# A change to a kernel

A Trainium2 kernel in raw Bass for eight cores. Each change is traced through the code before it is run; then its result is given, and at the end why.

## The inputs

From the reference program:

~~~python
kernel_name = 'mk_recurrent_d1_jaxref_2048_e0c6b1'
~~~

The reference program's inputs, by name, type and shape, before any split over the cores:

~~~text
L0_attn_feat_patch: float32 [8, 2048, 2048]
L0_attn_ln_w: float32 [2048]
L0_attn_ln_b: float32 [2048]
L0_attn_in_proj_W: float32 [96, 2048]
L0_attn_conv_w: float32 [96, 1, 3]
L0_attn_conv_b: float32 [96]
L0_attn_x_proj_W: float32 [38, 96]
L0_attn_dt_proj_W: float32 [96, 6]
L0_attn_dt_proj_b: float32 [96]
L0_attn_A_log: float32 [96, 16]
L0_attn_D_param: float32 [96]
L0_attn_out_proj_W: float32 [2048, 96]
L0_ffn_w1: float32 [5632, 2048]
L0_ffn_w2: float32 [2048, 5632]
L0_ffn_w3: float32 [5632, 2048]
~~~

## The kernel

This version passes the check below. Parts that the changes do not touch are left out, as marked.

~~~python
import numpy as np
from contextlib import ExitStack
import concourse.bass as bass
import concourse.mybir as mybir
from concourse.bass_utils import run_bass_kernel_spmd
F32 = mybir.dt.float32
BF16 = mybir.dt.bfloat16
I16 = mybir.dt.int16
F8 = mybir.dt.float8e4
AF = mybir.ActivationFunctionType
ALU = mybir.AluOpType
AXX = mybir.AxisListType.X
L = 2048
C = 2048
H = 5632
D = 96
NST = 16
RK = 6
EPS = 1e-5
NT = L // 128
NCC = C // 128
HB = 512
NHB = H // HB
NK2 = H // 128
EARLY = 5
WN = float(H * C)
NX = 5
NSTG = 4
HP = H // 4
HL = L // 2
NB = 6
NG = 8
UNITS = [("a", hb, t) for hb in range(EARLY) for t in range(NT)]
# ... lines 34 to 38 left out
U3 = len(UNITS)
for _hb in range(EARLY, NHB):
    for _t in range(NT):
        UNITS += [("a", _hb, _t), ("b", _hb, _t)]
NU = len(UNITS)
UI = {u: i for i, u in enumerate(UNITS)}
AORD = {u: i for i, u in enumerate([x for x in UNITS if x[0] == "a"])}
BORD = {u: i for i, u in enumerate([x for x in UNITS if x[0] == "b"])}
UB = [x for x in UNITS if x[0] == "b"]
NEARLY = EARLY * NT
REP = 8
def gslot_a(j):
    return j if j < NEARLY else NEARLY + j
def gslot_b(k):
    return NEARLY + k
def nstore(g):
    return g // NG if g < NEARLY else g // NG - 1
def nload(g):
    return (g - NEARLY) // NG
WBLK = [("1", hb) for hb in range(EARLY)] + [("3", hb) for hb in W3EARLY]
for _hb in range(EARLY, NHB):
    WBLK += [("1", _hb), ("3", _hb)]
WIDX = {b: i for i, b in enumerate(WBLK)}
def units_of(b):
    return [UI[("a" if b[0] == "1" else "b", b[1], t)] for t in range(NT)]
FIRST_U = {min(units_of(b)): b for b in WBLK}
END_U = {b: max(units_of(b)) for b in WBLK}
PRO = [[] for _ in range(NT)]
AFTER = [[] for _ in range(NU)]
PIECES = []
def _put(where, piece):
    PIECES.append(piece)
    where.append(len(PIECES) - 1)
_m1 = [("m", "1", b, q) for b in range(1, NHB) for q in range(4)]
for _t in range(1, NT - 1):
    for _ in range((_t * 33) // 14 - ((_t - 1) * 33) // 14):
        _put(PRO[_t], _m1.pop(0))
TAIL = []
# ... lines 77 to 90 left out
    elif _u in _pick:
# ... lines 92 to 103 left out
for _hb in range(EARLY, NHB):
    _q = [("q", m, _hb + 1, q) for m in "13" for q in range(4)] if _hb + 1 < NHB else []
    for _t in range(NT):
        _w = AFTER[UI[("b", _hb, _t)]]
        if _q and _t in (0, 1, 3, 4, 6, 7, 9, 10):
# ... lines 109 to 114 left out
            _n = 1 if _t >= 1 and len(_q2) > (30 if _hb == NHB - 3 else 15) else 0
            for _ in range(_n):
                _put(_w, _q2.pop(0))
        elif 1 <= _t <= 8:
            for _ in range(2):
                if _q2:
                    _put(_w, _q2.pop(0))
# ... lines 122 to 125 left out
NP = len(PIECES)
PASS_DONE = {}
QORD = {}
MPASS = {}
_n = 0
for _t in range(NT):
# ... lines 132 to 138 left out
VSUM = {p: i for i, p in enumerate(p for p in TAIL if PIECES[p][0] == "v")}
# ... lines 140 to 160 left out
PASS_END = _n
NQ = len(QORD)
QPIECE = {PIECES[p][1:]: p for p in QORD}
N_AT = 12
N_WQ = 2
N_SP = 17
QX_DIR = list(range(N_AT + N_SP, NK2))
QX_SPL = list(range(N_AT + N_WQ, N_AT + N_SP))
SPILL = list(range(N_AT, N_AT + N_SP))
SPILL_P = {QPIECE[("2", k, 0)]: k for k in SPILL}
SPILL_SLOT = {s: [p for p in SPILL_P if p % NSTG == s] for s in range(NSTG)}
def qx_home(k):
    if k in QX_DIR:
        i = k - QX_DIR[0]
        return i // 2, i % 2
    i = len(QX_DIR) + k - QX_SPL[0]
    return i // 2, i % 2
U_SPL, U_DU, U_BC0 = 20, 26, 34
U_SC0, SCD = 84, 5
SCAN_AT = {U_SC0 + SCD * s: s for s in range(2 * NST)}
EXP_AT = {}
# ... lines 182 to 186 left out
def build_core_program():
    nc = bass.Bass("TRN2", target_bir_lowering=False)
    dr = {}
    def din(name, shp, dt=F32, kind="ExternalInput"):
        dr[name] = nc.dram_tensor(name, list(shp), dt, kind=kind).ap()
# ... lines 192 to 207 left out
    din("h_scr", (L, H), kind="Internal")
    din("a_scr", (EARLY, NT, 128, HB), kind="Internal")
    din("w2q_scr", (NK2, 128, C), F8, kind="Internal")
    din("bc_scr", (REP, 2 * NST + 1, L), kind="Internal")
    wsrc = {"1": dr["w1B"], "3": dr["w3B"]}
    es = ExitStack()
    SB = lambda n, shp, dt=F32: es.enter_context(nc.sbuf_tensor(n, list(shp), dt))
    SEM = lambda n: es.enter_context(nc.semaphore(n))
    qx = SB("qx", (128, NT * C), BF16)
    wq = SB("wq", (128, 4 * 8192), F8)
    stg = SB("stg", (128, NSTG * 2048))
    i16 = SB("i16", (128, 2 * 2048), I16)
    sh = SB("sh", (128, 6 * HB))
    yb = SB("yb", (D, L))
    at = SB("at", (128, 46 * 256))
# ... lines 223 to 236 left out
    hsd = SB("hsd", (128, NT))
# ... lines 238 to 248 left out
    WS = {"1": 0, "3": 1, "2": 2}
# ... lines 250 to 255 left out
    def mcol(p):
        kind, m, b, q = PIECES[p]
        i = MC0[m] + (b if m == "2" else 4 * b + q)
        return mtmp[:, i:i + 1]
# ... lines 260 to 275 left out
    wqf = wq[:].bitcast(F32)
    zT = lambda t: wqf[:, (t % 4) * 2048:(t % 4 + 1) * 2048].rearrange(
        "p (a b) -> p a b", b=128)
    qb = lambda t: sh[:, (t % 3) * 1024:(t % 3 + 1) * 1024].bitcast(I16)
    qbb = lambda t: sh[:, (t % 3) * 1024:(t % 3 + 1) * 1024].bitcast(BF16)
    stg_s = lambda p: stg[:, (p % NSTG) * 2048:(p % NSTG + 1) * 2048]
    stg8 = lambda p: stg_s(p)[:, 0:512].bitcast(F8)
    i16_s = lambda n: i16[:, (n % 2) * 2048:(n % 2 + 1) * 2048]
    wq_s = lambda b: wq[:, (WIDX[b] % 4) * 8192:(WIDX[b] % 4 + 1) * 8192]
    KB = 256
    gs = lambda g: (sh[:, (g % NG) * HB:(g % NG + 1) * HB] if g % NG < 6
                    else (at[:, 44 * KB:46 * KB], sh2[:])[g % NG - 6])
# ... lines 288 to 293 left out
    half = lambda s: slice((s % 2) * HL, (s % 2 + 1) * HL)
    bcd_sb = at[0:2 * NST + RK, 8 * KB:16 * KB]
    ucv = at[0:D, 32 * KB:40 * KB]
    at8 = at[:].bitcast(F8)
    at2 = at[:].bitcast(BF16)
    wq2 = wq[:].bitcast(BF16)
    HT = [at2[:, 0:NK2 * 128], wq2[:, 8192:8192 + NK2 * 128]]
    outproj_sb = at[0:D, 11 * KB:19 * KB]
    qx8 = qx[:].bitcast(F8)
    def w2c(k):
        if k < N_AT:
            return at8[:, 19 * 1024 + k * 2048:19 * 1024 + (k + 1) * 2048]
        if k < N_AT + N_WQ:
            i = k - N_AT
            return wq[:, 27 * 1024 + i * 2048:27 * 1024 + (i + 1) * 2048]
        s, i = qx_home(k)
        return qx8[:, s * 4096 + i * 2048:s * 4096 + (i + 1) * 2048]
    xo = lambda t: wqf[:, (t % 2) * 2048:(t % 2 + 1) * 2048]
    gg = lambda v: sh[:, (v % 3) * HB:(v % 3 + 1) * HB]
    rr = lambda v: sh[:, (3 + v % 3) * HB:(4 + v % 3) * HB]
    ps = [es.enter_context(nc.psum_tensor(f"ps{i}", [128, 512], F32)) for i in range(8)]
    bank = lambda i: ps[i % NB]
    s_cst = SEM("s_cst")
    s_xf = [SEM(f"s_xf{i}") for i in range(NX)]
    s_x = [SEM(f"s_x{i}") for i in range(NX)]
    s_stg = [SEM(f"s_stg{i}") for i in range(NSTG)]
# ... lines 320 to 333 left out
    s_pc = SEM("s_pc")
# ... lines 335 to 337 left out
    s_thr = SEM("s_thr")
    s_q2 = SEM("s_q2")
    s_w2s = [SEM(f"s_w2s{i}") for i in range(NSTG)]
    s_mm = SEM("s_mm")
# ... lines 342 to 344 left out
    s_gs = [SEM(f"s_gs{i}") for i in range(NG)]
# ... lines 346 to 359 left out
    s_ya = SEM("s_ya")
    s_hc = SEM("s_hc")
    s_ht = [SEM(f"s_ht{i}") for i in range(2)]
    s_op = SEM("s_op")
    s_w2l = SEM("s_w2l")
    s_mf = SEM("s_mf")
    s_po = SEM("s_po")
    s_g = SEM("s_g")
    s_ev = SEM("s_ev")
    s_xo = [SEM(f"s_xo{i}") for i in range(2)]
    s_o = [SEM(f"s_o{i}") for i in range(2)]
    NCST = 10
    def bank_wait(eng, i):
        k = i - NB
        if k < 0:
            return
        if k >= NU:
            eng.wait_ge(s_g, k - NU + 1)
        elif UNITS[k][0] == "a":
            eng.wait_ge(s_ea, AORD[UNITS[k]] + 1)
        else:
            eng.wait_ge(s_eb, BORD[UNITS[k]] + 1)
    blk_ctx = nc.Block("main")
    blk = blk_ctx.__enter__()
    @blk.sync
    def _(sy):
        def first_x(t):
            sy.dma_start(out=xt(t), in_=dr["x"][t * 128:(t + 1) * 128, :]
                         ).then_inc(s_xf[t], 16)
        for t in range(NX):
            first_x(t)
        def slot_wait(o):
            if o in VSUM:
                sy.wait_ge(s_vs, VSUM[o] + 1)
            elif o in SPILL_P:
                sy.wait_ge(s_w2s[o % NSTG], 16 * (SPILL_SLOT[o % NSTG].index(o) + 1))
            elif o < NP:
                sy.wait_ge(s_pc, PASS_DONE[o])
            else:
                sy.wait_ge(s_pc, PASS_END + (o - NP) + 1)
        def load_piece(p):
            kind, m, b, q = PIECES[p]
            if p >= NSTG:
                slot_wait(p - NSTG)
            src = dr["w2T"][b] if m == "2" else wsrc[m][b, q]
            sy.dma_start(out=stg_s(p), in_=src).then_inc(s_stg[p % NSTG], 16)
        def load_h(t, j):
            n = 4 * t + j
            p = NP + n
            slot_wait(p - NSTG)
            if j == 0:
                g = gslot_b(BORD[("b", NHB - 1, t)])
                sy.wait_ge(s_gs[g % NG], 16 * (nstore(g) + 1))
            sy.dma_start(out=stg_s(p)[:, 0:HP],
                         in_=dr["h_scr"][t * 128:(t + 1) * 128, j * HP:(j + 1) * HP]
                         ).then_inc(s_stg[p % NSTG], 16)
        def turn_h(t, j):
            n = 4 * t + j
            sy.wait_ge(s_q2, NQ + n + 1)
            if t >= 2 and j == 0:
                sy.wait_ge(s_mf, 4 * (t - 2) + 4)
            sy.dma_start_transpose(
                out=HT[t % 2][:, j * HP:(j + 1) * HP]
                .rearrange("p (a b) -> p a b", b=128),
                in_=i16_s(NQ + n)[:, 0:HP].bitcast(BF16)
            ).then_inc(s_ht[n % 2], 16)
        def load_x(t):
            if t >= 2:
                sy.wait_ge(s_o[t % 2], 64 * (t // 2))
            sy.dma_start(out=xo(t), in_=dr["x"][t * 128:(t + 1) * 128, :]
                         ).then_inc(s_xo[t % 2], 16)
        for t in range(NT):
            for p in PRO[t]:
                load_piece(p)
            if t == 0:
                sy.dma_start(out=inproj_sb, in_=dr["inprojT"][:]).then_inc(s_cst, 16)
                for src, dst in (("lnw", lnw_sb), ("lnb", lnb_sb),
                                 ("Alog", A_sb[:]), ("Dp", Dp_c),
# ... lines 438 to 443 left out
        for u in range(NU):
            for p in AFTER[u]:
                load_piece(p)
            kind, hb, t = UNITS[u]
            if u == U3 + 112:
                sy.wait_ge(s_ya, 2 * NST)
                sy.dma_start(out=outproj_sb, in_=dr["outprojT"][:]).then_inc(s_op, 16)
            if kind == "b" and hb == NHB - 1 and t >= 8:
                if t == 8:
                    for j in range(4):
                        load_h(0, j)
                if t >= 9:
                    turn_h((t - 9) // 4, (t - 9) % 4)
                if 9 <= t <= 12:
                    load_h(1, t - 9)
        turn_h(1, 3)
        sy.wait_ge(s_mm, NU)
        load_x(0)
        for j in range(4):
            load_h(2, j)
        for t in range(NT):
            if t + 1 < NT:
                load_x(t + 1)
            if t >= 1 and t + 1 < NT:
                for j in range(4):
                    turn_h(t + 1, j)
                    if t + 2 < NT:
                        load_h(t + 2, j)
        for i in range(2):
            sy.wait_ge(s_o[i], 64 * (NT // 2))
    @blk.gpsimd
    def _(g):
# ... lines 476 to 493 left out
        def load_bc(s):
            n = s // 2
            if s == 0:
                g.wait_ge(s_bcs, 16 * REP)
                g.wait_ge(s_du, 1)
            if s >= 2:
                g.wait_ge(s_yp, s - 1)
                g.wait_ge(s_ya, s - 1)
            g.dma_start(out=Bn(s), in_=dr["bc_scr"][:, n:n + 1, half(s)]
                        .to_broadcast([REP, D // REP, HL])).then_inc(s_bl[s % 2], 16)
            g.dma_start(out=Cn(s), in_=dr["bc_scr"][:, NST + n:NST + n + 1, half(s)]
                        .to_broadcast([REP, D // REP, HL])).then_inc(s_cl[s % 2], 16)
        def add_y(s):
            g.wait_ge(s_yp, s + 1)
            g.tensor_tensor(yb[:, half(s)], yb[:, half(s)], Cn(s), ALU.add
                            ).then_inc(s_ya, 1)
        for u in range(NU):
# ... lines 511 to 530 left out
            if u >= 2:
                for p in AFTER[u - 2]:
                    if p in SPILL_P:
                        g.wait_ge(s_q2, QORD[p] + 1)
                        g.dma_start(out=dr["w2q_scr"][SPILL_P[p]], in_=stg8(p)
                                    ).then_inc(s_w2s[p % NSTG], 16)
            if kind == "b" and hb == NHB - 1 and t == 0:
                for i in range(NSTG):
                    g.wait_ge(s_w2s[i], 16 * len(SPILL_SLOT[i]))
                for k in range(N_AT, N_AT + N_WQ):
                    g.dma_start(out=w2c(k), in_=dr["w2q_scr"][k]).then_inc(s_w2l, 16)
            if kind == "b" and hb == NHB - 1:
                g.wait_ge(s_mm, u + 1)
                for k in QX_SPL:
                    if qx_home(k)[0] == t:
                        g.dma_start(out=w2c(k), in_=dr["w2q_scr"][k]
                                    ).then_inc(s_w2l, 16)
        for v in range(4 * NT):
            t, cb = v // 4, v % 4
            g.wait_ge(s_ev, v + 1)
            g.dma_start(out=dr["out"][t * 128:(t + 1) * 128, cb * 512:(cb + 1) * 512],
                        in_=xo(t)[:, cb * 512:(cb + 1) * 512]).then_inc(s_o[t % 2], 16)
    @blk.tensor
    def _(pe):
        def in_proj(t):
            g, o = t // 4, (t % 4) * 128
            pe.wait_ge(s_fold, 1)
            if t % 4 == 0 and g >= 2:
                pe.wait_ge(s_ipe, g - 1)
            pe.wait_ge(s_zev, 4 * t + 4)
            for c in range(NCC):
                ins = pe.matmul(ps[6 + g % 2][0:D, o:o + 128],
                                inproj_sb[:, c * D:(c + 1) * D], zT(t)[:, c, :],
                                start=(c == 0), stop=(c == NCC - 1))
            ins.then_inc(s_ip, 1)
        def turn_q(t):
            pe.wait_ge(s_qb, t + 1)
            for b in range(2):
                if t >= 1:
                    pe.wait_ge(s_qev, 2 * (t - 1) + b + 1)
                bk = ps[4 + b][:].bitcast(BF16)
                for c in range(8):
                    ins = pe.transpose(bk[:, c * 128:(c + 1) * 128],
                                       qbb(t)[:, (8 * b + c) * 128:(8 * b + c + 1) * 128],
                                       identb)
                ins.then_inc(s_qt, 1)
# ... lines 577 to 601 left out
        def mean_total(i, m, b):
            pe.wait_ge(s_msum, i)
            pe.matmul(ps[b][:, 0:1], onesm[:], wcol(m), start=True, stop=True
                      ).then_inc(s_mtot, 1)
        def delta_in(j):
            pe.matmul(ps[4 + j][0:D, :], dtT_sb[2 * NST:2 * NST + RK, :],
                      bcd_sb[2 * NST:2 * NST + RK, j * 512:(j + 1) * 512],
                      start=True, stop=True).then_inc(s_pj, 1)
# ... lines 610 to 632 left out
        for u in range(NB, NU):
# ... lines 634 to 636 left out
            for c in range(NCC):
                if u in FIRST_U and c % 4 == 0:
                    pe.wait_ge(s_q2, QORD[QPIECE[(m, hb, c // 4)]] + 1)
                ins = pe.matmul(bank(u)[:], qx[:, t * C + c * 128:t * C + (c + 1) * 128],
                                wq_s((m, hb))[:, c * HB:(c + 1) * HB],
                                start=(c == 0), stop=(c == NCC - 1))
            ins.then_inc(s_mm, 1)
            if u == U_FIN3:
                mean_total(2, "3", 6)
            if u == U_TOT2:
                mean_total(3, "2", 6)
        pe.wait_ge(s_op, 16)
        pe.wait_ge(s_ya, 2 * NST)
        for v in range(4 * NT):
            t, cb = v // 4, v % 4
            cols = slice(cb * 512, (cb + 1) * 512)
            if v >= 2:
                pe.wait_ge(s_ev, v - 1)
            else:
                pe.wait_ge(s_thr, 3)
            pe.matmul(ps[6 + v % 2][:], yb[:, t * 128:(t + 1) * 128], outproj_sb[:, cols],
                      start=True, stop=True).then_inc(s_po, 1)
            bank_wait(pe, NU + v)
            if cb == 0:
                for i in range(2):
                    pe.wait_ge(s_ht[i], 16 * (2 * t + 2))
            if v == 0:
                pe.wait_ge(s_q2, NQ)
                pe.wait_ge(s_w2l, 16 * N_SP)
            for k in range(NK2):
                ins = pe.matmul(bank(NU + v)[:], HT[t % 2][:, k * 128:(k + 1) * 128],
                                w2c(k)[:, cols], start=(k == 0), stop=(k == NK2 - 1))
            ins.then_inc(s_mf, 1)
    @blk.vector
    def _(v):
        def x_stats(t):
            b6 = bst[:, (t % 2) * 24:(t % 2 + 1) * 24]
            if t < NX:
                v.wait_ge(s_xf[t], 16)
            else:
                v.wait_ge(s_x[t % NX], 16 * (t // NX))
            for i in range(4):
                v.bn_stats(b6[:, 6 * i:6 * i + 6], xt(t)[:, i * 512:(i + 1) * 512])
            v.drain()
            v.bn_aggr(mv[:, 2 * t:2 * t + 2], b6).then_inc(s_st, 1)
# ... lines 682 to 704 left out
        def ip_out(g):
            v.wait_ge(s_ip, 4 * g + 4)
            v.tensor_single_scalar(xin[:, g * 512:(g + 1) * 512], ps[6 + g % 2][0:D, :],
                                   bvec_c, ALU.add).then_inc(s_ipe, 1)
# ... lines 709 to 723 left out
        def mean_sum(m):
            v.drain()
            v.wait_ge(s_pc, MPASS[m])
            v.tensor_reduce(wcol(m), mtmp[:, MC0[m]:MC1[m]], AXX, ALU.add
                            ).then_inc(s_msum, 1)
        def mean_scale(i, m):
            v.wait_ge(s_mtot, i)
            v.tensor_scalar(winv(m), ps[3 if m == "1" else 6][:, 0:1], 1.0 / WN, EPS, ALU.mult, ALU.max)
            v.drain()
            if m == "2":
                v.tensor_single_scalar(w2h_c, winv(m), 1.0 / 127.0, ALU.mult)
            else:
                v.tensor_single_scalar((sx1 if m == "1" else sx3)[:], sxi[:], winv(m),
                                       ALU.mult)
            v.reciprocal(wscale(m), winv(m))
            v.drain()
            v.tensor_copy(th[:, 10:11], wscale(m)).then_inc(s_thr, 1)
        def dual_sum(p):
            v.wait_ge(s_stg[p % NSTG], 16 * (p // NSTG + 1))
            src = stg_s(p)[:, 0:1024] if p == D1[-1] else stg_s(p)
            v.tensor_reduce(mcol(p), src, AXX, ALU.add, apply_absolute_value=True)
        def clip_piece(p):
# ... lines 746 to 748 left out
            if m == "2":
                dst = stg8(p) if p in SPILL_P else w2c(b)
                if b == 0:
                    v.wait_ge(s_ya, 2 * NST)
                if b in QX_DIR:
                    v.wait_ge(s_mm, UI[("b", NHB - 1, qx_home(b)[0])] + 1)
            else:
                dst = wq_s((m, b))[:, q * 2048:(q + 1) * 2048]
                i = WIDX[(m, b)]
# ... lines 758 to 763 left out
        def h_scale(t):
            c1 = slice(t, t + 1)
            mx = hst[:, t:t + 1]
            v.drain()
            v.tensor_reduce(mx, hmx[:, t * NHB:(t + 1) * NHB], AXX, ALU.max)
            v.drain()
            v.tensor_scalar(mx, mx, sx3[:, c1], EPS, ALU.mult, ALU.max)
            v.drain()
            v.reciprocal(hst[:, NT + t:NT + t + 1], mx)
            v.tensor_single_scalar(hsd[:, c1], mx, w2h_c, ALU.mult)
            v.drain()
            v.tensor_scalar(hsq[:, c1], hst[:, NT + t:NT + t + 1], sx3[:, c1], 127.0,
                            ALU.mult, ALU.mult).then_inc(s_hc, 1)
        def h_cast(n):
            v.wait_ge(s_pc, PASS_END + n + 1)
            pc = i16_s(NQ + n)[:, 0:HP]
            v.tensor_copy(pc.bitcast(BF16), pc).then_inc(s_q2, 1)
        def tail_sum(p):
            v.wait_ge(s_stg[p % NSTG], 16 * (p // NSTG + 1))
            v.tensor_reduce(mcol(p), stg_s(p), AXX, ALU.add, apply_absolute_value=True
                            ).then_inc(s_vs, 1)
        def bcd_out(j):
            v.wait_ge(s_pj, j + 1)
            v.tensor_copy(bcd_sb[:, j * 512:(j + 1) * 512], ps[j][0:2 * NST + RK, :]
                          ).then_inc(s_pje, 1)
        def delta_out(j):
            v.wait_ge(s_pj, 4 + j + 1)
            v.tensor_single_scalar(spt[:, j * 512:(j + 1) * 512], ps[4 + j][0:D, :],
                                   dtb_c, ALU.add).then_inc(s_pje, 1)
# ... lines 793 to 822 left out
        for u in range(NU):
            kind, hb, t = UNITS[u]
            if kind == "b":
# ... lines 826 to 836 left out
                v.tensor_reduce(hmx[:, t * NHB + hb:t * NHB + hb + 1], gs(g), AXX, ALU.max,
                                apply_absolute_value=True).then_inc(s_hm, 1)
                if hb == NHB - 1:
                    h_scale(t)
                    if t >= 10:
                        h_cast(t - 10)
            if u >= 2:
                for p in AFTER[u - 2]:
                    if PIECES[p][0] == "q":
# ... lines 846 to 876 left out
                    v.tensor_copy(carry_c, Bn(s)[:, HL - 1:HL])
                v.wait_ge(s_cl[s % 2], 16 * (s // 2 + 1))
                v.tensor_tensor(Cn(s), Bn(s), Cn(s), ALU.mult).then_inc(s_yp, 1)
        for n in (6, 7):
            h_cast(n)
        for w in range(4 * NT):
            t, cb = w // 4, w % 4
            c1 = slice(t, t + 1)
            cols = slice(cb * 512, (cb + 1) * 512)
            if cb == 0:
                v.wait_ge(s_xo[t % 2], 16 * (t // 2 + 1))
            if w == 0:
                for i in range(NG):
                    v.wait_ge(s_gs[i], 16 * (len(range(i, NEARLY + NT * NHB, NG)) - 1))
            v.tensor_scalar(rr(w), xo(t)[:, cols], mv[:, 2 * t:2 * t + 1], r1c(t),
                            ALU.subtract, ALU.mult)
            v.wait_ge(s_po, w + 1)
            v.drain()
            v.tensor_tensor(rr(w), ps[6 + w % 2][:], rr(w), ALU.add)
            v.drain()
            v.wait_ge(s_g, w + 1)
            v.tensor_tensor(rr(w), rr(w), gg(w), ALU.mult)
            v.drain()
            v.tensor_tensor(xo(t)[:, cols], rr(w), xo(t)[:, cols], ALU.add).then_inc(s_ev, 1)
            if 1 <= t < NT - 1 and cb in (0, 1):
                for j in (2 * cb, 2 * cb + 1):
                    h_cast(4 * (t + 1) + j)
    @blk.scalar
    def _(sc):
        sc.preload_act_table_set("sqrt_and_others")
        sc.wait_ge(s_gset, 1)
        def x_roots(t):
            va = mv[:, 2 * t + 1:2 * t + 2]
            sc.wait_ge(s_st, t + 1)
            sc.activation(stds[:, 2 * t:2 * t + 1], va, AF.Sqrt, bias=eps_c)
            sc.activation(stds[:, 2 * t + 1:2 * t + 2], va, AF.Sqrt, scale=1.0 + EPS,
                          bias=eps2_c).then_inc(s_sq, 1)
        def z_out(t):
            for b in range(4):
                sc.wait_ge(s_zt, 4 * t + b + 1)
                if t >= 4 and b == 0:
                    sc.wait_ge(s_ip, t - 3)
                sc.activation(zT(t)[:, 4 * b:4 * b + 4, :],
                              ps[b][:].rearrange("p (a b) -> p a b", b=128), AF.Copy
                              ).then_inc(s_zev, 1)
        def q_out(t):
            for b in range(2):
                sc.wait_ge(s_qt, 2 * t + b + 1)
                sc.activation(qx[:, t * C + b * 1024:t * C + (b + 1) * 1024],
                              ps[4 + b][:].bitcast(BF16), AF.Copy).then_inc(s_qev, 1)
        def sum_piece(p):
            sc.wait_ge(s_stg[p % NSTG], 16 * (p // NSTG + 1))
            sc.activation(stg_s(p), stg_s(p), AF.Abs, accum_out=mcol(p)).then_inc(s_pc, 1)
        def scale_piece(p):
            n = QORD[p]
            sc.wait_ge(s_stg[p % NSTG], 16 * (p // NSTG + 1))
            if n >= 2:
                sc.wait_ge(s_q2, n - 1)
            sc.activation(i16_s(n), stg_s(p), AF.Copy, scale=wscale(PIECES[p][1])
                          ).then_inc(s_pc, 1)
        def h_piece(n):
            t = n // 4
            p = NP + n
            sc.wait_ge(s_stg[p % NSTG], 16 * (p // NSTG + 1))
            if n % 4 == 0:
                sc.wait_ge(s_hc, t + 1)
            if n >= 2:
                sc.wait_ge(s_ht[n % 2], 16 * ((n - 2) // 2 + 1))
            else:
                sc.wait_ge(s_q2, NQ - 1 + n)
            sc.activation(i16_s(NQ + n)[:, 0:HP], stg_s(p)[:, 0:HP], AF.Copy,
                          scale=hsq[:, t:t + 1]).then_inc(s_pc, 1)
        def load_gate(k):
            kind, hb, t = UB[k]
            g = gslot_b(k)
            sc.wait_ge(s_gs[g % NG], 16 * nstore(g))
            sc.dma_start(out=gs(g), in_=dr["a_scr"][hb, t]
                         ).then_inc(s_al[g % NG], 16)
        def store_h(k):
            kind, hb, t = UB[k]
            g = gslot_b(k)
            sc.wait_ge(s_hm, k + 1)
            sc.dma_start(out=dr["h_scr"][t * 128:(t + 1) * 128, hb * HB:(hb + 1) * HB],
                         in_=gs(g)).then_inc(s_gs[g % NG], 16)
# ... lines 961 to 980 left out
        sc.activation(i16_s(1).bitcast(BF16), stg_s(p), AF.Abs, accum_out=mcol(p)
                      ).then_inc(s_pc, 1)
# ... lines 983 to 991 left out
        def pass_piece(p):
            if PIECES[p][0] == "m":
                sum_piece(p)
            elif PIECES[p][0] == "q":
                if PIECES[p][1] == "2":
                    sc.wait_ge(s_thr, 3)
                scale_piece(p)
        sc.wait_ge(s_pje, 8)
        sc.activation(delta, spt, AF.Relu, scale=0.001)
# ... lines 1001 to 1005 left out
        for u in range(NU):
# ... lines 1007 to 1051 left out
                sc.activation(A_sb[:], A_sb[:], AF.Copy, scale=-1.0)
                sc.activation(spt, spt, AF.Ln, bias=one_c).then_inc(s_sp, 1)
                sc.preload_act_table_set("silu_and_others")
            if kind == "b" and hb == NHB - 1 and t >= 9:
                h_piece(t - 9)
        store_h(NT * NHB - 1)
        h_piece(7)
        for w in range(4 * NT):
            t, cb = w // 4, w % 4
            sc.wait_ge(s_mf, w + 1)
            if w == 0:
                for i in range(NG):
                    sc.wait_ge(s_gs[i], 16 * (len(range(i, NEARLY + NT * NHB, NG)) - 1))
            if w >= 3:
                sc.wait_ge(s_ev, w - 2)
            sc.activation(gg(w), bank(NU + w)[:], AF.Silu, scale=hsd[:, t:t + 1]
                          ).then_inc(s_g, 1)
            if 1 <= t < NT - 1 and cb in (0, 1):
                for j in (2 * cb, 2 * cb + 1):
                    h_piece(4 * (t + 1) + j)
    blk_ctx.__exit__(None, None, None)
    es.close()
    return nc
_PROG_CACHE = {}
def _get_prog():
    if "nc" not in _PROG_CACHE:
        _PROG_CACHE["nc"] = build_core_program()
    return _PROG_CACHE["nc"]
# ... lines 1080 to 1085 left out
    def blocks(w):
        w = f32(w).reshape(NHB, HB, 4, 4, 128).transpose(0, 2, 4, 3, 1)
        return np.ascontiguousarray(w).reshape(NHB, 4, 128, 4 * HB)
# ... lines 1089 to 1115 left out
~~~

## The check

Each version is built for the chip and then run in the instruction-level simulator with its race detector on. The run must end, and the outputs must be finite and agree with the reference within bounds. A version can fail by a data race, a semaphore race, a deadlock, NaN or inf, wrong values, a read of memory that it has not written, or a refusal by the build. The simulator fills memory that was never written with NaN and refuses most reads of bytes that still belong to an earlier tile.

## Change 1, to the kernel above

~~~diff
--- before.py
+++ after.py
@@ -7,6 +7,7 @@
 BF16 = mybir.dt.bfloat16
 I16 = mybir.dt.int16
 F8 = mybir.dt.float8e4
+F16 = mybir.dt.float16
 AF = mybir.ActivationFunctionType
 ALU = mybir.AluOpType
 AXX = mybir.AxisListType.X
@@ -115,7 +116,7 @@
             _n = 1 if _t >= 1 and len(_q2) > (30 if _hb == NHB - 3 else 15) else 0
             for _ in range(_n):
                 _put(_w, _q2.pop(0))
-        elif 1 <= _t <= 8:
+        elif _t <= 7:
             for _ in range(2):
                 if _q2:
                     _put(_w, _q2.pop(0))
@@ -161,20 +162,26 @@
 PASS_END = _n
 NQ = len(QORD)
 QPIECE = {PIECES[p][1:]: p for p in QORD}
-N_AT = 12
-N_WQ = 2
-N_SP = 17
-QX_DIR = list(range(N_AT + N_SP, NK2))
-QX_SPL = list(range(N_AT + N_WQ, N_AT + N_SP))
-SPILL = list(range(N_AT, N_AT + N_SP))
-SPILL_P = {QPIECE[("2", k, 0)]: k for k in SPILL}
+KH = NK2 // 2
+QH = KH // 2
+SPILL_P = {QPIECE[("2", k, 0)]: k for k in range(KH, NK2)}
 SPILL_SLOT = {s: [p for p in SPILL_P if p % NSTG == s] for s in range(NSTG)}
-def qx_home(k):
-    if k in QX_DIR:
-        i = k - QX_DIR[0]
-        return i // 2, i % 2
-    i = len(QX_DIR) + k - QX_SPL[0]
-    return i // 2, i % 2
+N_RB = KH - 2
+NP2 = NT // 2
+NQD = 2 * NP2
+P1, P6, P2, P7, P5, P3, P4 = range(1, 8)
+W_U2, W_11, W_U3, W_U4, W_22, W_12, W_21 = range(1, 8)
+LASTREAD = {P6: W_U2, P2: W_11, P7: W_U3, P5: W_22, P3: W_12, P4: W_21}
+NM1 = 7 * NQD
+NPS = 8
+def m_read(m):
+    return 7 * (m // 7) + LASTREAD[m % 7 + 1]
+def pair_done(P):
+    return 14 * (P + 1) if P < NP2 else NM1 + 8 * (P - NP2 + 1)
+def h_tile(n):
+    t = (n % (2 * NT)) // 2
+    return t, (n // (2 * NT)) * KH * 128 + (n % 2) * HP
+NHP = 4 * NT
 U_SPL, U_DU, U_BC0 = 20, 26, 34
 U_SC0, SCD = 84, 5
 SCAN_AT = {U_SC0 + SCD * s: s for s in range(2 * NST)}
@@ -208,6 +215,7 @@
     din("h_scr", (L, H), kind="Internal")
     din("a_scr", (EARLY, NT, 128, HB), kind="Internal")
     din("w2q_scr", (NK2, 128, C), F8, kind="Internal")
+    din("part_scr", (L, C), kind="Internal")
     din("bc_scr", (REP, 2 * NST + 1, L), kind="Internal")
     wsrc = {"1": dr["w1B"], "3": dr["w3B"]}
     es = ExitStack()
@@ -279,6 +287,7 @@
     qb = lambda t: sh[:, (t % 3) * 1024:(t % 3 + 1) * 1024].bitcast(I16)
     qbb = lambda t: sh[:, (t % 3) * 1024:(t % 3 + 1) * 1024].bitcast(BF16)
     stg_s = lambda p: stg[:, (p % NSTG) * 2048:(p % NSTG + 1) * 2048]
+    hst_s = lambda n: stg[:, (n % 2) * 2048:(n % 2) * 2048 + HP]
     stg8 = lambda p: stg_s(p)[:, 0:512].bitcast(F8)
     i16_s = lambda n: i16[:, (n % 2) * 2048:(n % 2 + 1) * 2048]
     wq_s = lambda b: wq[:, (WIDX[b] % 4) * 8192:(WIDX[b] % 4 + 1) * 8192]
@@ -297,20 +306,42 @@
     at8 = at[:].bitcast(F8)
     at2 = at[:].bitcast(BF16)
     wq2 = wq[:].bitcast(BF16)
-    HT = [at2[:, 0:NK2 * 128], wq2[:, 8192:8192 + NK2 * 128]]
-    outproj_sb = at[0:D, 11 * KB:19 * KB]
     qx8 = qx[:].bitcast(F8)
+    qx2 = qx[:].bitcast(F16)
+    stg1 = stg[:].bitcast(F8)
+    HT = [qx2[:, 12 * 1024:12 * 1024 + 2 * KH * 128], qx2[:, 24 * 1024:24 * 1024 + 2 * KH * 128]]
+    S = lambda j: qx2[:, 18 * 1024 + j * QH * 128:18 * 1024 + (j + 1) * QH * 128]
+    def Ah(P, i, half):
+        o = (i * KH + half * QH) * 128
+        return HT[P % 2][:, o:o + QH * 128]
+    T1 = lambda i: wq[:, (16 + i) * 1024:(17 + i) * 1024]
+    T2 = lambda i: qx8[:, i * 1024:(i + 1) * 1024]
+    T3 = lambda i: at8[:, (2 * i + 1) * 1024:(2 * i + 2) * 1024]
+    T4 = lambda i: qx8[:, (12 + i) * 1024:(13 + i) * 1024]
+    outproj_sb = at[0:D, 16 * KB:24 * KB]
     def w2c(k):
-        if k < N_AT:
-            return at8[:, 19 * 1024 + k * 2048:19 * 1024 + (k + 1) * 2048]
-        if k < N_AT + N_WQ:
-            i = k - N_AT
-            return wq[:, 27 * 1024 + i * 2048:27 * 1024 + (i + 1) * 2048]
-        s, i = qx_home(k)
-        return qx8[:, s * 4096 + i * 2048:s * 4096 + (i + 1) * 2048]
-    xo = lambda t: wqf[:, (t % 2) * 2048:(t % 2 + 1) * 2048]
+        if k < KH:
+            return at8[:, k * 2048:(k + 1) * 2048]
+        i = k - KH
+        if i < 8:
+            return wq[:, i * 2048:(i + 1) * 2048]
+        if i < 10:
+            return wq[:, 27 * 1024 + (i - 8) * 2048:27 * 1024 + (i - 7) * 2048]
+        if i < 12:
+            return qx8[:, 60 * 1024 + (i - 10) * 2048:60 * 1024 + (i - 9) * 2048]
+        if i < N_RB:
+            return stg1[:, 16 * 1024 + (i - 12) * 2048:16 * 1024 + (i - 11) * 2048]
+        return at8[:, 40 * 1024 + (i - N_RB) * 2048:40 * 1024 + (i - N_RB + 1) * 2048]
+    B11 = lambda i: w2c(i)[:, 0:1024]
+    B12 = lambda i: w2c(i)[:, 1024:2048]
+    B21 = lambda i: w2c(QH + i)[:, 0:1024]
+    B22 = lambda i: w2c(QH + i)[:, 1024:2048]
+    xo = lambda t: at[:, (t % 2) * 2048:(t % 2 + 1) * 2048]
+    pt = lambda t: at[:, 24 * KB + (t % 2) * 2048:24 * KB + (t % 2 + 1) * 2048]
     gg = lambda v: sh[:, (v % 3) * HB:(v % 3 + 1) * HB]
     rr = lambda v: sh[:, (3 + v % 3) * HB:(4 + v % 3) * HB]
+    cs = lambda q, i: gs(4 * (q % 2) + i)
+    E_21, E_22, E_12, E_11 = range(4)
     ps = [es.enter_context(nc.psum_tensor(f"ps{i}", [128, 512], F32)) for i in range(8)]
     bank = lambda i: ps[i % NB]
     s_cst = SEM("s_cst")
@@ -360,9 +391,17 @@
     s_ya = SEM("s_ya")
     s_hc = SEM("s_hc")
     s_ht = [SEM(f"s_ht{i}") for i in range(2)]
+    s_tf = SEM("s_tf")
+    s_sf = SEM("s_sf")
     s_op = SEM("s_op")
     s_w2l = SEM("s_w2l")
+    s_w2x = SEM("s_w2x")
     s_mf = SEM("s_mf")
+    s_dv = SEM("s_dv")
+    s_ac = SEM("s_ac")
+    s_pa = [SEM(f"s_pa{i}") for i in range(2)]
+    s_pl = [SEM(f"s_pl{i}") for i in range(2)]
+    s_cb = SEM("s_cb")
     s_po = SEM("s_po")
     s_g = SEM("s_g")
     s_ev = SEM("s_ev")
@@ -373,9 +412,7 @@
         k = i - NB
         if k < 0:
             return
-        if k >= NU:
-            eng.wait_ge(s_g, k - NU + 1)
-        elif UNITS[k][0] == "a":
+        if UNITS[k][0] == "a":
             eng.wait_ge(s_ea, AORD[UNITS[k]] + 1)
         else:
             eng.wait_ge(s_eb, BORD[UNITS[k]] + 1)
@@ -403,31 +440,41 @@
                 slot_wait(p - NSTG)
             src = dr["w2T"][b] if m == "2" else wsrc[m][b, q]
             sy.dma_start(out=stg_s(p), in_=src).then_inc(s_stg[p % NSTG], 16)
-        def load_h(t, j):
-            n = 4 * t + j
-            p = NP + n
-            slot_wait(p - NSTG)
-            if j == 0:
-                g = gslot_b(BORD[("b", NHB - 1, t)])
+        def load_h(n):
+            t, col = h_tile(n)
+            if n < 2:
+                slot_wait(max(p for p in range(NP) if p % NSTG == n))
+            else:
+                sy.wait_ge(s_pc, PASS_END + n - 1)
+            if n % 2 == 0:
+                g = gslot_b(BORD[("b", EARLY if n < 2 * NT else NHB - 1, t)])
                 sy.wait_ge(s_gs[g % NG], 16 * (nstore(g) + 1))
-            sy.dma_start(out=stg_s(p)[:, 0:HP],
-                         in_=dr["h_scr"][t * 128:(t + 1) * 128, j * HP:(j + 1) * HP]
-                         ).then_inc(s_stg[p % NSTG], 16)
-        def turn_h(t, j):
-            n = 4 * t + j
+            sy.dma_start(out=hst_s(n), in_=dr["h_scr"][t * 128:(t + 1) * 128, col:col + HP]
+                         ).then_inc(s_stg[n % 2], 16)
+        def turn_h(n):
+            P = n // 4
             sy.wait_ge(s_q2, NQ + n + 1)
-            if t >= 2 and j == 0:
-                sy.wait_ge(s_mf, 4 * (t - 2) + 4)
+            if n % 4 == 0 and P >= 2:
+                sy.wait_ge(s_mf, pair_done(P - 2))
+            if n < 4:
+                sy.wait_ge(s_mm, UI[("b", NHB - 1, 8)] + 1)
+            elif n < 8:
+                sy.wait_ge(s_mm, UI[("b", NHB - 1, 14)] + 1)
             sy.dma_start_transpose(
-                out=HT[t % 2][:, j * HP:(j + 1) * HP]
-                .rearrange("p (a b) -> p a b", b=128),
-                in_=i16_s(NQ + n)[:, 0:HP].bitcast(BF16)
+                out=Ah(P, n // 2 % 2, n % 2).rearrange("p (a b) -> p a b", b=128),
+                in_=i16_s(NQ + n)[:, 0:HP].bitcast(F16)
             ).then_inc(s_ht[n % 2], 16)
         def load_x(t):
             if t >= 2:
                 sy.wait_ge(s_o[t % 2], 64 * (t // 2))
             sy.dma_start(out=xo(t), in_=dr["x"][t * 128:(t + 1) * 128, :]
                          ).then_inc(s_xo[t % 2], 16)
+            for i in range(2):
+                sy.wait_ge(s_pa[i], 64 * (t // 2 + 1))
+            if t >= 2:
+                sy.wait_ge(s_ev, 4 * (t - 2) + 4)
+            sy.dma_start(out=pt(t), in_=dr["part_scr"][t * 128:(t + 1) * 128, :]
+                         ).then_inc(s_pl[t % 2], 16)
         for t in range(NT):
             for p in PRO[t]:
                 load_piece(p)
@@ -445,30 +492,30 @@
             for p in AFTER[u]:
                 load_piece(p)
             kind, hb, t = UNITS[u]
-            if u == U3 + 112:
-                sy.wait_ge(s_ya, 2 * NST)
+            if kind == "b" and hb == NHB - 1 and t >= 9:
+                n = t - 9
+                if t == 9:
+                    load_h(0)
+                    load_h(1)
+                turn_h(n)
+                load_h(n + 2)
+        for n in range(7, NHP):
+            if n == 4 * (NP2 + 1):
+                sy.wait_ge(s_mf, NM1)
+                for i in range(KH - N_RB):
+                    sy.dma_start(out=w2c(KH + N_RB + i), in_=dr["w2q_scr"][KH + N_RB + i]
+                                 ).then_inc(s_w2x, 16)
                 sy.dma_start(out=outproj_sb, in_=dr["outprojT"][:]).then_inc(s_op, 16)
-            if kind == "b" and hb == NHB - 1 and t >= 8:
-                if t == 8:
-                    for j in range(4):
-                        load_h(0, j)
-                if t >= 9:
-                    turn_h((t - 9) // 4, (t - 9) % 4)
-                if 9 <= t <= 12:
-                    load_h(1, t - 9)
-        turn_h(1, 3)
-        sy.wait_ge(s_mm, NU)
-        load_x(0)
-        for j in range(4):
-            load_h(2, j)
-        for t in range(NT):
-            if t + 1 < NT:
-                load_x(t + 1)
-            if t >= 1 and t + 1 < NT:
-                for j in range(4):
-                    turn_h(t + 1, j)
-                    if t + 2 < NT:
-                        load_h(t + 2, j)
+                load_x(0)
+            P = n // 4 - NP2 - 1
+            if n % 4 == 0 and P >= 0:
+                load_x(2 * P + 1)
+            turn_h(n)
+            if n + 2 < NHP:
+                load_h(n + 2)
+            if n % 4 == 3 and P >= 0:
+                load_x(2 * P + 2)
+        load_x(NT - 1)
         for i in range(2):
             sy.wait_ge(s_o[i], 64 * (NT // 2))
     @blk.gpsimd
@@ -534,17 +581,31 @@
                         g.wait_ge(s_q2, QORD[p] + 1)
                         g.dma_start(out=dr["w2q_scr"][SPILL_P[p]], in_=stg8(p)
                                     ).then_inc(s_w2s[p % NSTG], 16)
-            if kind == "b" and hb == NHB - 1 and t == 0:
-                for i in range(NSTG):
-                    g.wait_ge(s_w2s[i], 16 * len(SPILL_SLOT[i]))
-                for k in range(N_AT, N_AT + N_WQ):
-                    g.dma_start(out=w2c(k), in_=dr["w2q_scr"][k]).then_inc(s_w2l, 16)
-            if kind == "b" and hb == NHB - 1:
-                g.wait_ge(s_mm, u + 1)
-                for k in QX_SPL:
-                    if qx_home(k)[0] == t:
-                        g.dma_start(out=w2c(k), in_=dr["w2q_scr"][k]
-                                    ).then_inc(s_w2l, 16)
+        g.wait_ge(s_mm, NU)
+        for i in range(NSTG):
+            g.wait_ge(s_w2s[i], 16 * len(SPILL_SLOT[i]))
+        g.wait_ge(s_pc, PASS_END)
+        for i in range(2):
+            for w in range(4):
+                g.dma_start(out=w2c(KH + 4 * i + w), in_=dr["w2q_scr"][KH + 4 * i + w]
+                            ).then_inc(s_w2l, 16)
+        def store_part(q, e, i, h):
+            t, cb = 2 * (q // 2) + i, q % 2 + 2 * h
+            g.dma_start(out=dr["part_scr"][t * 128:(t + 1) * 128, cb * 512:(cb + 1) * 512],
+                        in_=cs(q, e)).then_inc(s_pa[q % 2], 16)
+        for q in range(NQD):
+            if 1 <= q <= 4:
+                for i in range(8 + 3 * (q - 1), 8 + 3 * q):
+                    g.dma_start(out=w2c(KH + i), in_=dr["w2q_scr"][KH + i]
+                                ).then_inc(s_w2l, 16)
+            g.wait_ge(s_dv, 7 * q + W_11)
+            store_part(q, E_11, 0, 0)
+            g.wait_ge(s_dv, 7 * q + W_22)
+            store_part(q, E_22, 1, 1)
+            g.wait_ge(s_dv, 7 * q + W_12)
+            store_part(q, E_12, 0, 1)
+            g.wait_ge(s_dv, 7 * q + W_21)
+            store_part(q, E_21, 1, 0)
         for v in range(4 * NT):
             t, cb = v // 4, v % 4
             g.wait_ge(s_ev, v + 1)
@@ -645,28 +706,72 @@
                 mean_total(2, "3", 6)
             if u == U_TOT2:
                 mean_total(3, "2", 6)
-        pe.wait_ge(s_op, 16)
-        pe.wait_ge(s_ya, 2 * NST)
+        def wait_read(m):
+            if m % 7 + 1 == P1:
+                pe.wait_ge(s_ac, m // 7 + 1)
+            else:
+                pe.wait_ge(s_dv, m_read(m))
+        def product(q, i, lhs, rhs):
+            m = 7 * q + i - 1
+            if m >= NPS:
+                wait_read(m - NPS)
+            elif m < NB:
+                bank_wait(pe, NU + (m - NU) % NB)
+            for c in range(QH):
+                ins = pe.matmul(ps[m % NPS][:], lhs[:, c * 128:(c + 1) * 128],
+                                rhs(c)[:, (q % 2) * 512:(q % 2 + 1) * 512],
+                                start=(c == 0), stop=(c == QH - 1))
+            ins.then_inc(s_mf, 1)
+        pe.wait_ge(s_q2, NQ)
+        pe.wait_ge(s_tf, 4 * QH)
+        for q in range(NQD):
+            P = q // 2
+            if q % 2 == 0:
+                for i in range(2):
+                    pe.wait_ge(s_ht[i], 16 * (2 * P + 2))
+            product(q, P1, Ah(P, 0, 0), B11)
+            pe.wait_ge(s_sf, 4 * P + 2)
+            product(q, P6, S(1), T2)
+            product(q, P2, Ah(P, 0, 1), B21)
+            pe.wait_ge(s_sf, 4 * P + 3)
+            product(q, P7, S(2), T3)
+            product(q, P5, S(0), T1)
+            pe.wait_ge(s_sf, 4 * P + 4)
+            product(q, P3, S(3), B22)
+            product(q, P4, Ah(P, 1, 1), T4)
+        def out_proj(v):
+            t, cb = v // 4, v % 4
+            if v >= 2:
+                pe.wait_ge(s_ev, v - 1)
+            else:
+                pe.wait_ge(s_dv, 7 * NQD)
+            pe.matmul(ps[6 + v % 2][:], yb[:, t * 128:(t + 1) * 128],
+                      outproj_sb[:, cb * 512:(cb + 1) * 512],
+                      start=True, stop=True).then_inc(s_po, 1)
+        pe.wait_ge(s_w2l, 16 * N_RB)
         for v in range(4 * NT):
             t, cb = v // 4, v % 4
             cols = slice(cb * 512, (cb + 1) * 512)
-            if v >= 2:
-                pe.wait_ge(s_ev, v - 1)
+            if v >= NB:
+                pe.wait_ge(s_cb, v - NB + 1)
             else:
-                pe.wait_ge(s_thr, 3)
-            pe.matmul(ps[6 + v % 2][:], yb[:, t * 128:(t + 1) * 128], outproj_sb[:, cols],
-                      start=True, stop=True).then_inc(s_po, 1)
-            bank_wait(pe, NU + v)
-            if cb == 0:
+                wait_read(NM1 - NPS + v)
+            if t % 2 == 0 and cb == 0:
                 for i in range(2):
-                    pe.wait_ge(s_ht[i], 16 * (2 * t + 2))
+                    pe.wait_ge(s_ht[i], 16 * (2 * (NP2 + t // 2) + 2))
+            for k in range(KH):
+                if v == 0 and k == N_RB:
+                    pe.wait_ge(s_w2x, 16 * (KH - N_RB))
+                lhs = Ah(NP2 + t // 2, t % 2, k // QH)
+                c = k % QH
+                ins = pe.matmul(bank(v)[:], lhs[:, c * 128:(c + 1) * 128],
+                                w2c(KH + k)[:, cols], start=(k == 0), stop=(k == KH - 1))
+            ins.then_inc(s_mf, 1)
             if v == 0:
-                pe.wait_ge(s_q2, NQ)
-                pe.wait_ge(s_w2l, 16 * N_SP)
-            for k in range(NK2):
-                ins = pe.matmul(bank(NU + v)[:], HT[t % 2][:, k * 128:(k + 1) * 128],
-                                w2c(k)[:, cols], start=(k == 0), stop=(k == NK2 - 1))
-            ins.then_inc(s_mf, 1)
+                pe.wait_ge(s_op, 16)
+            else:
+                out_proj(v - 1)
+        out_proj(4 * NT - 1)
     @blk.vector
     def _(v):
         def x_stats(t):
@@ -750,8 +855,6 @@
                 dst = stg8(p) if p in SPILL_P else w2c(b)
                 if b == 0:
                     v.wait_ge(s_ya, 2 * NST)
-                if b in QX_DIR:
-                    v.wait_ge(s_mm, UI[("b", NHB - 1, qx_home(b)[0])] + 1)
             else:
                 dst = wq_s((m, b))[:, q * 2048:(q + 1) * 2048]
                 i = WIDX[(m, b)]
@@ -777,7 +880,30 @@
         def h_cast(n):
             v.wait_ge(s_pc, PASS_END + n + 1)
             pc = i16_s(NQ + n)[:, 0:HP]
-            v.tensor_copy(pc.bitcast(BF16), pc).then_inc(s_q2, 1)
+            v.tensor_copy(pc.bitcast(F16), pc).then_inc(s_q2, 1)
+        def w2_sum(n):
+            f, i = n // QH, n % QH
+            if i == 0:
+                v.drain()
+            if f == 0:
+                v.tensor_tensor(T1(i), B12(i), B11(i), ALU.subtract, saturate=False).then_inc(s_tf, 1)
+            elif f == 1:
+                v.tensor_tensor(T2(i), B22(i), T1(i), ALU.subtract, saturate=False).then_inc(s_tf, 1)
+            elif f == 2:
+                v.tensor_tensor(T4(i), B21(i), T2(i), ALU.subtract, saturate=False).then_inc(s_tf, 1)
+            else:
+                v.tensor_tensor(T3(i), B22(i), B12(i), ALU.subtract, saturate=False).then_inc(s_tf, 1)
+        def h_sum(P, j):
+            if j == 0:
+                for i in range(2):
+                    v.wait_ge(s_ht[i], 16 * (2 * P + 2))
+                v.tensor_tensor(S(0), Ah(P, 1, 0), Ah(P, 1, 1), ALU.add).then_inc(s_sf, 1)
+            elif j == 1:
+                v.tensor_tensor(S(1), S(0), Ah(P, 0, 0), ALU.subtract).then_inc(s_sf, 1)
+            elif j == 2:
+                v.tensor_tensor(S(2), Ah(P, 0, 0), Ah(P, 1, 0), ALU.subtract).then_inc(s_sf, 1)
+            else:
+                v.tensor_tensor(S(3), Ah(P, 0, 1), S(1), ALU.subtract).then_inc(s_sf, 1)
         def tail_sum(p):
             v.wait_ge(s_stg[p % NSTG], 16 * (p // NSTG + 1))
             v.tensor_reduce(mcol(p), stg_s(p), AXX, ALU.add, apply_absolute_value=True
@@ -838,8 +964,16 @@
                                 apply_absolute_value=True).then_inc(s_hm, 1)
                 if hb == NHB - 1:
                     h_scale(t)
-                    if t >= 10:
-                        h_cast(t - 10)
+                    if t >= 9:
+                        h_cast(t - 9)
+                    for n in range(3 * t, min(3 * t + 3, 4 * QH)):
+                        w2_sum(n)
+                    if t == NT - 2:
+                        v.wait_ge(s_mm, UI[("b", NHB - 1, 11)] + 1)
+                        v.drain()
+                        for j in range(4):
+                            h_sum(0, j)
+                            v.drain()
             if u >= 2:
                 for p in AFTER[u - 2]:
                     if PIECES[p][0] == "q":
@@ -877,17 +1011,40 @@
                     v.tensor_copy(carry_c, Bn(s)[:, HL - 1:HL])
                 v.wait_ge(s_cl[s % 2], 16 * (s // 2 + 1))
                 v.tensor_tensor(Cn(s), Bn(s), Cn(s), ALU.mult).then_inc(s_yp, 1)
-        for n in (6, 7):
-            h_cast(n)
-        for w in range(4 * NT):
+        for i in range(NG):
+            v.wait_ge(s_gs[i], 16 * (len(range(i, NEARLY + NT * NHB, NG)) - 1))
+        for q in range(NQD):
+            P, e = q // 2, q % 2
+            n0 = 4 * P + 6 + 2 * e
+            b = lambda i: ps[(7 * q + i - 1) % NPS][:]
+            def add(i, dst, x, y):
+                v.drain()
+                v.wait_ge(s_mf, 7 * q + i)
+                v.tensor_tensor(dst, x, y, ALU.add).then_inc(s_dv, 1)
+            if q >= 2:
+                v.wait_ge(s_pa[e], 64 * (q // 2))
+            u2, u3, u4 = cs(q, E_22), cs(q, E_21), cs(q, E_12)
+            v.wait_ge(s_ac, q + 1)
+            add(P6, u2, b(P6), cs(q, E_11))
+            add(P2, cs(q, E_11), b(P2), cs(q, E_11))
+            add(P7, u3, b(P7), u2)
+            if n0 < NHP:
+                h_cast(n0)
+            add(P5, u4, b(P5), u2)
+            add(P5, cs(q, E_22), b(P5), u3)
+            add(P3, cs(q, E_12), b(P3), u4)
+            if n0 + 1 < NHP:
+                h_cast(n0 + 1)
+            if e == 1 and P + 1 < NP2:
+                for j in range(4):
+                    v.drain()
+                    h_sum(P + 1, j)
+            add(P4, cs(q, E_21), b(P4), u3)
+        def finish(w):
             t, cb = w // 4, w % 4
-            c1 = slice(t, t + 1)
             cols = slice(cb * 512, (cb + 1) * 512)
             if cb == 0:
                 v.wait_ge(s_xo[t % 2], 16 * (t // 2 + 1))
-            if w == 0:
-                for i in range(NG):
-                    v.wait_ge(s_gs[i], 16 * (len(range(i, NEARLY + NT * NHB, NG)) - 1))
             v.tensor_scalar(rr(w), xo(t)[:, cols], mv[:, 2 * t:2 * t + 1], r1c(t),
                             ALU.subtract, ALU.mult)
             v.wait_ge(s_po, w + 1)
@@ -898,9 +1055,22 @@
             v.tensor_tensor(rr(w), rr(w), gg(w), ALU.mult)
             v.drain()
             v.tensor_tensor(xo(t)[:, cols], rr(w), xo(t)[:, cols], ALU.add).then_inc(s_ev, 1)
-            if 1 <= t < NT - 1 and cb in (0, 1):
-                for j in (2 * cb, 2 * cb + 1):
-                    h_cast(4 * (t + 1) + j)
+        for i in range(2):
+            v.wait_ge(s_pa[i], 64 * NP2)
+        for w in range(4 * NT):
+            t, cb = w // 4, w % 4
+            cols = slice(cb * 512, (cb + 1) * 512)
+            if cb == 0:
+                v.wait_ge(s_pl[t % 2], 16 * (t // 2 + 1))
+            v.wait_ge(s_mf, NM1 + w + 1)
+            v.tensor_tensor(pt(t)[:, cols], bank(w)[:], pt(t)[:, cols], ALU.add
+                            ).then_inc(s_cb, 1)
+            if w >= 1:
+                finish(w - 1)
+            n = 4 * NP2 + 6 + w // 2
+            if w % 2 == 1 and n < NHP:
+                h_cast(n)
+        finish(4 * NT - 1)
     @blk.scalar
     def _(sc):
         sc.preload_act_table_set("sqrt_and_others")
@@ -935,16 +1105,15 @@
             sc.activation(i16_s(n), stg_s(p), AF.Copy, scale=wscale(PIECES[p][1])
                           ).then_inc(s_pc, 1)
         def h_piece(n):
-            t = n // 4
-            p = NP + n
-            sc.wait_ge(s_stg[p % NSTG], 16 * (p // NSTG + 1))
-            if n % 4 == 0:
+            t = h_tile(n)[0]
+            sc.wait_ge(s_stg[n % 2], 16 * (len(range(n % 2, NP, NSTG)) + n // 2 + 1))
+            if n % 2 == 0:
                 sc.wait_ge(s_hc, t + 1)
             if n >= 2:
                 sc.wait_ge(s_ht[n % 2], 16 * ((n - 2) // 2 + 1))
             else:
                 sc.wait_ge(s_q2, NQ - 1 + n)
-            sc.activation(i16_s(NQ + n)[:, 0:HP], stg_s(p)[:, 0:HP], AF.Copy,
+            sc.activation(i16_s(NQ + n)[:, 0:HP], hst_s(n), AF.Copy,
                           scale=hsq[:, t:t + 1]).then_inc(s_pc, 1)
         def load_gate(k):
             kind, hb, t = UB[k]
@@ -1052,23 +1221,33 @@
                 sc.activation(A_sb[:], A_sb[:], AF.Copy, scale=-1.0)
                 sc.activation(spt, spt, AF.Ln, bias=one_c).then_inc(s_sp, 1)
                 sc.preload_act_table_set("silu_and_others")
-            if kind == "b" and hb == NHB - 1 and t >= 9:
-                h_piece(t - 9)
+            if kind == "b" and hb == NHB - 1 and t >= 8 and t - 8 < 6:
+                h_piece(t - 8)
         store_h(NT * NHB - 1)
-        h_piece(7)
+        for q in range(NQD):
+            if q >= 2:
+                sc.wait_ge(s_pa[q % 2], 64 * (q // 2))
+            else:
+                i = 4 * q + E_11
+                sc.wait_ge(s_gs[i], 16 * (len(range(i, NEARLY + NT * NHB, NG)) - 1))
+            sc.wait_ge(s_mf, 7 * q + P1)
+            sc.activation(cs(q, E_11), ps[7 * q % NPS][:], AF.Copy).then_inc(s_ac, 1)
+            for n in (4 * (q // 2) + 6 + 2 * (q % 2), 4 * (q // 2) + 7 + 2 * (q % 2)):
+                if n < NHP:
+                    h_piece(n)
+        for i in range(2):
+            sc.wait_ge(s_pa[i], 64 * NP2)
         for w in range(4 * NT):
             t, cb = w // 4, w % 4
-            sc.wait_ge(s_mf, w + 1)
-            if w == 0:
-                for i in range(NG):
-                    sc.wait_ge(s_gs[i], 16 * (len(range(i, NEARLY + NT * NHB, NG)) - 1))
+            cols = slice(cb * 512, (cb + 1) * 512)
+            sc.wait_ge(s_cb, w + 1)
             if w >= 3:
                 sc.wait_ge(s_ev, w - 2)
-            sc.activation(gg(w), bank(NU + w)[:], AF.Silu, scale=hsd[:, t:t + 1]
+            sc.activation(gg(w), pt(t)[:, cols], AF.Silu, scale=hsd[:, t:t + 1]
                           ).then_inc(s_g, 1)
-            if 1 <= t < NT - 1 and cb in (0, 1):
-                for j in (2 * cb, 2 * cb + 1):
-                    h_piece(4 * (t + 1) + j)
+            n = 4 * NP2 + 6 + w // 2
+            if w % 2 == 0 and n < NHP:
+                h_piece(n)
     blk_ctx.__exit__(None, None, None)
     es.close()
     return nc
~~~

### Trace

**Step 1. The hunks in order.**
- F16 is added. Last-block `q` pieces move from `1 <= _t <= 8` to `_t <= 7`.
- Constants are replaced: KH=22, QH=11, N_RB=20, NP2=8, NQD=16, NM1=112, NHP=64; SPILL_P covers k=22..43.
- `part_scr` is added. Views HT, S, T1..T4, w2c, xo, pt and cs are placed over qx, wq, at, stg, sh and sh2.
- Semaphores s_tf, s_sf, s_w2x, s_dv, s_ac, s_pa, s_pl and s_cb are added; `bank_wait` loses its tail branch.
- Sync: load_h, turn_h and load_x are rewritten per n.
- GpSimd: w2q loads move after the units, and partial stores are added.
- PE: seven-product phase, then the second half of K.
- Vector: w2_sum, h_sum, the adds, and a new h_cast schedule.
- Scalar: a new h_piece schedule, the E_11 copy, and Silu from pt.

**Step 2. Does the product algebra hold?** S0=A21+A22, S1=S0−A11, S2=A11−A21, S3=A12−S1. T1=B12−B11, T2=B22−T1, T4=B21−T2, T3=B22−B12. The adds give u2=P1+P6, E_11=P1+P2, u3=u2+P7, u4=u2+P5, E_22=u3+P5, E_12=u4+P3, E_21=u3+P4. T4 carries the opposite sign to the usual form, so adding P4 is right. Values are integers: S stays within 4·127=508 and T within 4, if clip_piece leaves ternary weights; its lines are partly left out.

**Step 3. Do the views collide?** In qx elements, T2 is 0..5632 (t 0..2), T4 6144..11776 (t 3..5), HT[0] 12288..17920 (t 6..8), S 18432..24064 (t 9..11), HT[1] 24576..30208 (t 12..14), and w2c(32..33) 30720..32768 (t 15). turn_h waits for s_mm of t=8 and t=14; h_sum waits for t=11. T3(i) lies exactly on B12(i), which no product reads. w2c(21) ends at byte 45056, which is 44 KiB, just before gs(6). In the second phase xo is 0..16 KiB, outproj 16..24, pt 24..40, w2c(42..43) 40..44, all behind `sy.wait_ge(s_mf, NM1)`. These are disjoint.

**Step 4. PSUM reuse.** Product m takes bank m%8. For m=0, (0−352)%6=2 makes bank_wait name unit 348, and 348%6=0, the right bank. Later products wait for m−8: P1 through s_ac, the others through LASTREAD (1,2,3,5,6,7), which matches the order of the seven adds. At the second phase v=0 waits for m=104, bank 0, and out_proj waits for all of s_dv. The Trainium skill gives bank × quadrant as the collision unit; these waits separate the engines.

**Step 5. Partial stores.** Each q adds 64 to s_pa[q%2]. Both writers of the cs buffers wait for `64 * (q // 2)` when q≥2. load_x(t) waits for 64·(t//2+1) on both, covering q=2P and 2P+1. cb=q%2+2h matches column h·1024+(q%2)·512. The counts agree.

**Step 6. The h pipeline, by hand.** Scalar runs `if kind == "b" and hb == NHB - 1 and t >= 8 and t - 8 < 6: h_piece(t - 8)`. That is n=0 at t=8 through n=5 at t=13. After the units, q=0 issues `4 * (q // 2) + 6 + 2 * (q % 2)` and the next number: n=6,7; q=1 issues 8,9. Each n occurs once.

Vector runs `if t >= 9: h_cast(t - 9)`: t=9 gives 0, t=12 gives 3, t=15 gives 6. Then q=0 has `n0 = 4 * P + 6 + 2 * e` = 6, with `h_cast(n0)` after the P7 add and h_cast(7) after P3. q=1 gives 8 and 9. So n=6 is cast at t=15 and again at q=0. The replaced code cast 0..5 in the loop and 6,7 afterwards, with no repeat.

**Step 7. Does the cast at t=15 hang instead?** It waits for s_pc PASS_END+7, which is h_piece(6). Scalar reaches that after store_h(175) and s_mf≥1. store_h needs s_hm=176, incremented by the reduce that precedes this cast in Vector's stream. Product 0 needs s_tf=44 (w2_sum 42,43 run at t=14), turns 0..3, and unit 348 evacuated. h_piece(6) needs load_h(6), issued after turn_h(4), and s_ht[0]≥48, met by turn_h(4). turn_h(4) needs h_cast(4), at t=13, and matmul t=14. None needs Vector beyond t=15's cast, so no cycle closes and the first h_cast(6) runs, making s_q2 NQ+7.

**Step 8. What does the second cast meet?** turn_h(6) waits only `sy.wait_ge(s_q2, NQ + n + 1)` = NQ+7, the value the first cast supplies (its other waits are s_mm only, as P=1). Its DMA then reads `i16_s(NQ + 6)[:, 0:HP]`. The second h_cast(6) waits for s_pc PASS_END+7, already met, and writes the same bytes through `pc.bitcast(F16)`. Between the two casts Vector waits on s_gs, s_ac and s_mf up to product 4. Those products need s_ht≥32 only, from turns 0..3; nothing waits for turn 6, which would make s_ht[0] 64. The DMA read and Vector write are unordered.

**Step 9. Consequences.** The second cast raises s_q2 to NQ+8, so turn_h(7) may start before h_cast(7), and possibly before h_piece(7) finishes writing the other i16 slot. From there every turn is released one cast early. Separately, the second cast reads fp16 bit patterns as int16: 1.0 is 0x3c00, becoming 15360. If turn 6 reads after it, values are grossly wrong as well.

**Step 10. Remaining places.** The spill stores keep their s_q2 and s_w2s waits. h_scr blocks of one t share slot t%8, so one s_gs count covers all earlier blocks of that row. These show no earlier fault.

**Step 11. Forecast.** The duplicate cast of n=6 leaves the transpose DMA and a Vector write to the i16 buffer unordered on every schedule, with further early transposes after it. The race detector should meet this before the output comparison sees corrupted values. A data race is the expected failure; wrong values rank second.

Verdict before the run: it fails with a data race (chance of passing: 4 in 100).

### Result

The version failed with a data race.

~~~text
RaceCondition: Single-core race (core 0)
WRITE(i16) without proper synchronization with prior op READ(i16) that updates s_ht0 to 64, but this WRITE only waited on s_ht0 >= 48. The prior op is SDMA packets on HWDGE queue of SP (qSPDynamicHW) engines 0,1,2,3,4,5,6,7,8,9,10,11,12,13,14,15 (#285 on engine 0).
Prior Instruction I-608 :  SP DmaTransposeAnt out=[dt.float16@qx_set+27392:[[32768, 128], [128, 11], [1, 128]]] in=[dt.float16@i16_set:[[4096, 128], [1, 1408]]] tile_src_rows=16 tile_src_cols=128  update:S[s_ht0]+=16
Current Instruction I-13859 : DVE TensorCopy out=[dt.float16@i16_set:[[4096, 128], [1, 1408]]] in=[dt.int16@i16_set:[[4096, 128], [1, 1408]]]  update:S[s_q2]++1
~~~

## Trying a fix

Step 8 found this. I-608 is turn_h(6): it reads i16 and takes s_ht0 to 64. I-13859 is the second h_cast(6), which knows only s_ht0 >= 48. The units must stop at n=5, as h_piece does; the q loop already casts 6 to 37.

~~~diff
--- before.py
+++ after.py
@@ -965,5 +965,5 @@
                 if hb == NHB - 1:
                     h_scale(t)
-                    if t >= 9:
+                    if 9 <= t < NT - 1:
                         h_cast(t - 9)
                     for n in range(3 * t, min(3 * t + 3, 4 * QH)):
~~~

Units t=9 to 14 cast 0 to 5, q=0 to 15 cast 6 to 37, and the last loop casts 38 to 63, so s_q2 counts each n once. turn_h(6) now waits for the q=0 cast, whose products need only turns 0 to 3, so no cycle closes. The remaining risk is a second fault in the product phase or the final phase, which the first run barely reached; the counts there agree by hand. Chance of passing: 80 in 100.

The patched version passed the check.

The patched version passes, which confirms that the second cast was the only fault the check met, and that no later one was hidden. It was not run on a chip. The patch cures the fault: each n is cast once. It gives up only the early cast of n=6 at t=15, so `turn_h(6)` waits for the one at q=0. Keeping that early cast and skipping n=6 in the q loop was another place; it was not tried.

## Why change 1 failed

An in-place conversion must run once per index, before the read that its count releases. `turn_h(n)` waits for s_q2 at NQ+n+1, which means "n is cast" only while each n adds one. The rule comes from the code's wait counts and the message. Before the change, the loop cast 0 to 5 and the lines after it cast 6 and 7, each once.

A chip could be harmed (not run): the Trainium skill's architecture page calls unsynchronised concurrent access to one memory a real hazard. The second cast also reads fp16 bits as int16, and the extra increment releases later turns early.

The trace in hindsight. The forecast was right. Steps 6 and 8 decided it.

Step 4 is false at "Later products wait for m−8": products 1 to 5 use `bank_wait`, and 6 and 7 take neither branch; only from m=8 on does the wait hold. Step 1 is also wrong that `load_x` is rewritten per n: it still goes by t and only gains waits and the load of `pt(t)`; nothing in the forecast rests on it.

The result supports step 7: the second cast was reached, so no deadlock came first. Step 9's early turns and wrong values also follow from the double cast, and the patched version has neither; no run shows them separately.

Step 2's ternary bound rests on the partly omitted `clip_piece`. Step 10's slot claim depends on the unit order (`UNITS`), part of which is left out.

To carry over. When in-place conversions move between a loop and a later pipeline, list every index each place issues: a repeated one both rewrites a buffer its DMA reader may hold and shifts the counting semaphore by one.
